# A change to a kernel

A Trainium2 kernel in raw Bass. Each change is traced through the code before it is run; then its result is given, and at the end why.

## The inputs

From the reference program:

~~~python
kernel_name = 'mk_adj_preln_d1_adj_r2_b7f4cd'
_drawn_inputs = setup_inputs
def setup_inputs(seed: int=0):
    np.random.seed(seed)
    _w = jnp.asarray
    def _rec_inputs():
        import jax
        import jax.numpy as jnp
        _gk = jax.random.key(seed)
        x = -0.0005207 + 1.001 * jax.random.normal(jax.random.fold_in(_gk, 1), (4096, 128), jnp.float32)
        _a = jax.random.bernoulli(jax.random.fold_in(_gk, 2), 0.00195312, (4096, 4096))
        _a = jnp.logical_or(_a, jnp.swapaxes(_a, -1, -2))
        _a = jnp.logical_or(_a, jnp.eye(4096, dtype=bool))
        _af = _a.astype(jnp.float32)
        adj = _af
        return (x, adj)
    x, adj = _rec_inputs()
    def _L0_gnn_setup():
        import jax, jax.numpy as jnp
        import numpy as np
        N = 4096
        EMB = 128
        EDGE_P = 0.004
        LN_EPS = 1e-05
        def _layernorm(h, g, b):
            mu = jnp.mean(h, axis=-1, keepdims=True)
            var = jnp.mean(jnp.square(h - mu), axis=-1, keepdims=True)
            return (h - mu) * jax.lax.rsqrt(var + LN_EPS) * g + b
        key = jax.random.key(seed)
        ks = jax.random.split(key, 10)
        x = jax.random.normal(ks[0], (N, EMB), dtype=jnp.float32)
        adj = (jax.random.uniform(ks[1], (N, N)) < EDGE_P).astype(jnp.float32)
        adj = jnp.fill_diagonal(adj, 1.0, inplace=False)
        s = 1.0 / np.sqrt(EMB)
        W1 = jax.random.normal(ks[2], (EMB, EMB), dtype=jnp.float32) * s
        b1 = jax.random.normal(ks[3], (EMB,), dtype=jnp.float32) * s
        W2 = jax.random.normal(ks[4], (EMB, EMB), dtype=jnp.float32) * s
        b2 = jax.random.normal(ks[5], (EMB,), dtype=jnp.float32) * s
        W3 = jax.random.normal(ks[6], (EMB, EMB), dtype=jnp.float32) * s
        b3 = jax.random.normal(ks[7], (EMB,), dtype=jnp.float32) * s
        ones = jnp.ones((EMB,), jnp.float32)
        zeros = jnp.zeros((EMB,), jnp.float32)
        return {'x': x, 'adj': adj, 'W1': W1, 'b1': b1, 'W2': W2, 'b2': b2, 'W3': W3, 'b3': b3, 'g1': ones, 'be1': zeros, 'g2': ones, 'be2': zeros, 'g3': ones, 'be3': zeros}
    _L0_gnn_all = _L0_gnn_setup()
    _L0_gnn_in = {k: v for k, v in _L0_gnn_all.items() if k in ('W1', 'b1', 'W2', 'b2', 'W3', 'b3', 'g1', 'be1', 'g2', 'be2', 'g3', 'be3')}
    del _L0_gnn_all
    return {'x': x, 'adj': adj, 'L0_gnn_W1': _L0_gnn_in['W1'], 'L0_gnn_b1': _L0_gnn_in['b1'], 'L0_gnn_W2': _L0_gnn_in['W2'], 'L0_gnn_b2': _L0_gnn_in['b2'], 'L0_gnn_W3': _L0_gnn_in['W3'], 'L0_gnn_b3': _L0_gnn_in['b3'], 'L0_gnn_g1': _L0_gnn_in['g1'], 'L0_gnn_be1': _L0_gnn_in['be1'], 'L0_gnn_g2': _L0_gnn_in['g2'], 'L0_gnn_be2': _L0_gnn_in['be2'], 'L0_gnn_g3': _L0_gnn_in['g3'], 'L0_gnn_be3': _L0_gnn_in['be3']}
def setup_inputs(seed=0):
    import zlib
    import numpy as np
    out = dict(_drawn_inputs(seed))
    spreads = {'L0_gnn_g1': (1.0, 0.2),
     'L0_gnn_be1': (0.0, 0.1),
     'L0_gnn_g2': (1.0, 0.2),
     'L0_gnn_be2': (0.0, 0.1),
     'L0_gnn_g3': (1.0, 0.2),
     'L0_gnn_be3': (0.0, 0.1)}
    factors = {}
    for name, (base, spread) in spreads.items():
        noise = np.random.default_rng([zlib.crc32(name.encode()), seed]).standard_normal(out[name].shape)
        drawn = base * np.exp(spread * noise) if base else spread * noise
        out[name] = jnp.asarray(drawn.astype(out[name].dtype))
    for name, factor in factors.items():
        out[name] = (out[name] * factor).astype(out[name].dtype)
    return out
~~~

## The kernel

This version passes the check below. Parts that the changes do not touch are left out, as marked.

~~~python
from contextlib import ExitStack
import concourse.bass as bass
from concourse import mybir
# ... lines 4 to 10 stand in the diff
AX = mybir.AxisListType
P = 128
N = 4096
E = 128
T = N // P
CW = 512
NC = N // CW
TC = CW // P
# ... lines 19 to 44 stand in the diff
LAST = 2 * NC
PACE, N_LAG, H_LAG = 12, 29, 33
# ... lines 47 to 50 left out
BACK_AT = []
# ... lines 52 to 56 left out
RUNS = [[0]]
for _q in range(1, LAST):
# ... lines 59 to 72 stand in the diff
    return i * len(STEPS[stage]) + (1 + T * sum(len(STEPS[s]) for s in range(stage)))
def after(stage, i, step):
    return tile_begins(stage, i) + (STEPS[stage].index(step) + 1)
def general_sync(nc, sp, m):
# ... lines 77 to 84 stand in the diff
                sp.wait_ge(m.step, after(stage, i, "result"))
                sp.dma_start(m.out[bass.ts(i, P), :], m.result[:, :]).then_inc(m.stored, 16)
    sp.wait_ge(m.stored, 16 * T)
def general_tensor(nc, pe, m):
# ... lines 89 to 95 stand in the diff
                last.then_inc(m.step, 1)
                pe.wait_ge(m.step, after(stage, i, "rowT_copied"))
# ... lines 98 to 107 left out
def general_scalar(nc, act, m):
    for stage in range(LAYERS + 1):
        with act.Fori(0, T) as i:
            if stage:
# ... lines 112 to 114 left out
                last.then_inc(m.step, 1)
            if stage < LAYERS:
                act.wait_ge(m.step, after(stage, i, "n_transposed"))
                nc.scalar.activation(m.nT[:, :], m.bank[1][:, 0:P], ACT.Copy).then_inc(m.step, 1)
# ... lines 119 to 124 stand in the diff
            nc.gpsimd.tensor_tensor(m.rstd[:, :], m.var[:, :], m.mhalf[:, 0:1], ALU.pow).then_inc(m.step, 1)
def general_vector(nc, dve, m):
    def carry():
        nc.vector.memset(m.carrier[:, :], 0.0)
    nc.vector.memset(m.eps[:, :], EPS).then_inc(m.step, 1)
    for stage in range(LAYERS + 1):
        with dve.Fori(0, T) as i:
            def then(ins, step):
                ins.then_inc(m.step, 1)
                dve.wait_ge(m.step, after(stage, i, step))
            if stage:
                dve.wait_ge(m.step, after(stage, i, "summed"))
                carry()
                then(nc.vector.tensor_copy(m.dinv_i[:, :], m.dinv[:, bass.ds(i, 1)]), "dinv_fetched")
                carry()
                then(nc.vector.tensor_copy(m.res_i[:, :], m.res[:, bass.ds(i, 1), :]), "residual_fetched")
                then(nc.vector.tensor_scalar(m.y[:, :], m.bank[0][:, 0:E], m.dinv_i[:, :], 0.0, ALU.mult, ALU.max),
                     "scaled")
# ... lines 143 to 151 stand in the diff
            then(nc.vector.bn_aggr(m.mv[:, :], m.st[:, :]), "moments")
            dve.wait_ge(m.step, after(stage, i, "rstd"))
# ... lines 154 to 171 left out
                then(nc.vector.tensor_tensor(m.result[:, :], m.n[:, :], m.xt[:, :], ALU.add), "result")
def build(nc, x, adj, w, b, g, be, out):
    x_v = x.rearrange("(t p) e -> p t e", p=P)
    out_v = out.rearrange("(t p) e -> p t e", p=P)
    adj_v = adj.rearrange("(t p) n -> t p n", p=P)
    ctx = ExitStack()
    with ctx:
        def sb(name, shape, dt):
            return ctx.enter_context(nc.sbuf_tensor(name, shape, dt))
# ... lines 181 to 200 stand in the diff
        dinv_out = sb("dinv_out", [P, T], FP32)
        mhalf = sb("mhalf", [P, TC], FP32)
        ones = sb("ones", [P, 1], FP32)
# ... lines 204 to 207 left out
        st = sb("st", [P, TC, 6], FP32)
        mv = sb("mv", [P, 2, TC, 2], FP32)
        vare = sb("vare", [P, 2, TC], FP32)
        rstd = sb("rstd", [P, 2, TC], FP32)
# ... lines 212 to 225 stand in the diff
            return ap.rearrange("p (t e) -> p t e", e=E)
        x_in = [sem(f"x_in{i}") for i in range(XPARTS)]
        params_in = sem("params_in")
        x_again = sem("x_again")
        slot_in = [sem(f"slot_in{i}") for i in range(SLOTS)]
        ident_0 = sem("ident_0")
        ident_ok = sem("ident_ok")
# ... lines 233 to 238 stand in the diff
        stat0 = sem("stat0")
# ... lines 240 to 253 stand in the diff
        y_ok = sem("y_ok")
# ... lines 255 to 262 left out
        nT_ok = sem("nT_ok")
        h_ps = sem("h_ps")
        h_ok = sem("h_ok")
        hi_ok = sem("hi_ok")
        lo_ok = sem("lo_ok")
        xb_ok = sem("xb_ok")
        ev_step = sem("ev_step")
        ev_ps = sem("ev_ps")
        clean_ok = sem("clean_ok")
        out_done = sem("out_done")
        class General:
# ... lines 274 to 290 stand in the diff
        m.row_in = sem("general_row_in")
        m.x_in = sem("general_x_in")
        m.stored = sem("general_stored")
        def unless_clean(eng):
            eng.wait_ge(clean_ok, 1)
            verdict = eng.alloc_register()
            eng.reg_load(verdict, clean[0:1, 0:1])
            return eng.If_eq(verdict, 0)
# ... lines 299 to 314 stand in the diff
                sp.dma_start(out_v[:, t0:t0 + nt, :], nres[:, t0:t0 + nt, :]).then_inc(out_done, 16)
            sp.wait_ge(out_done, 16 * (len(ITEMS) - LAST))
# ... lines 317 to 319 left out
        def _(pool):
            steps = [0]
            def chain(ins):
                steps[0] += 1
                ins.then_inc(pool_step, 1)
# ... lines 325 to 330 stand in the diff
                                    base=0, pattern=[[-1, P]], channel_multiplier=1).then_inc(ident_ok, 1)
            pool.wait_ge(ident_ok, 1)
            def rstd_of_x(i):
                pool.wait_ge(mv0_ok, i + 1)
                chain(nc.gpsimd.tensor_scalar(var0[:, :], mv0[:, :, 1], EPS, None, ALU.add))
                nc.gpsimd.tensor_tensor(rstd0[:, i * TC:(i + 1) * TC], var0[:, :], mhalf[:, :],
                                        ALU.pow).then_inc(rstd0_ok, 1)
            rstd_of_x(0)
# ... lines 339 to 345 stand in the diff
                                        ALU.mult).then_inc(dinv_ok, 1)
            nc.gpsimd.tensor_scalar(dinv_out[:, :], dinv[:, :], 1.0 / HS_SCALE, None, ALU.mult).then_inc(dout_ok, 1)
            def shift(q):
                l, _, t0, nt = ITEMS[q]
                pool.wait_ge(zg_ok, q + 1)
                nc.gpsimd.tensor_tensor(nres[:, t0:t0 + nt, :], tiles(yb[:, q % 2, :])[:, 0:nt, :],
                                        be_bc[:, l:l + 1, :].to_broadcast([P, nt, E]), ALU.add).then_inc(n_ok, 1)
# ... lines 353 to 358 stand in the diff
                pool.wait_ge(mv_ok, q + 1)
# ... lines 360 to 373 left out
        def _(act):
            tx = T // XPARTS
            for i in range(XPARTS):
                act.dma_start(x_sb[:, i * tx:(i + 1) * tx, :], x_v[:, i * tx:(i + 1) * tx, :]).then_inc(x_in[i], 16)
                if i == 0:
                    for l in range(LAYERS):
                        act.dma_start(w_sb[:, l, :], w[l]).then_inc(params_in, 16)
                        act.dma_start(b_bc[:, l, :], b[l].partition_broadcast(P)).then_inc(params_in, 16)
# ... lines 382 to 427 stand in the diff
            def standardise(q):
                act.wait_ge(rstd_ok, q + 1)
                y = tiles(yb[:, q % 2, :])
                for t in range(TC):
                    last = nc.scalar.activation(y[:, t, :], y[:, t, :], ACT.Identity, bias=nmr[:, q % 2, t:t + 1],
                                                scale=rstd[:, q % 2, t:t + 1])
# ... lines 434 to 448 stand in the diff
                ahead = 2 if run[0] == 0 else 1
                for q in run[:ahead]:
# ... lines 451 to 466 left out
                general_scalar(nc, act, m)
# ... lines 468 to 482 stand in the diff
                for t in range(TC):
# ... lines 484 to 492 left out
                for t in range(TC):
# ... lines 494 to 535 stand in the diff
                l, bk, t0, nt = ITEMS[q]
# ... lines 537 to 560 left out
            def gain(q):
                l, _, _, nt = ITEMS[q]
# ... lines 563 to 565 left out
            def result(q):
                _, _, t0, nt = ITEMS[q]
# ... lines 568 to 576 left out
                nc.vector.tensor_tensor(nres[:, t0:t0 + nt, :], y[:, 0:nt, :], xb[:, t0:t0 + nt, :],
                                        ALU.add).then_inc(n_ok, 1)
# ... lines 579 to 585 stand in the diff
                hs = hs_of[l + 1]
                dve.wait_ge(h_ok, q + 1)
                dve.wait_ge(hi_ok, q + 1)
# ... lines 589 to 600 stand in the diff
                    if q - 2 in run:
                        bias(q - 2)
                    if q - 1 in run:
# ... lines 604 to 668 stand in the diff
                for t in range(nt):
# ... lines 670 to 672 left out
            def transpose_n(q):
                _, bk, t0, nt = ITEMS[q]
# ... lines 675 to 678 left out
            def project(q):
# ... lines 680 to 710 stand in the diff
                accumulate(qs, k)
                for _ in qs:
                    g += 1
# ... lines 714 to 723 stand in the diff
                pe.wait_ge(lo_ok, e + 1)
# ... lines 725 to 727 left out
                if e < WIDE:
# ... lines 729 to 734 stand in the diff
                if k % TC == 0:
# ... lines 736 to 747 stand in the diff
                    products([q], k)
# ... lines 749 to 769 left out
~~~

## The check

Each version is built for the chip and then run in the instruction-level simulator with its race detector on. The run must end, and the outputs must be finite and agree with the reference within bounds. A version can fail by a data race, a semaphore race, a deadlock, NaN or inf, wrong values, a read of memory that it has not written, or a refusal by the build. The simulator fills memory that was never written with NaN and refuses most reads of bytes that still belong to an earlier tile.

## Change 1, to the kernel above

~~~diff
--- before.py
+++ after.py
@@ -4,7 +4,6 @@
 FP32 = mybir.dt.float32
 FP16 = mybir.dt.float16
 FP8 = mybir.dt.float8e4
-FP8W = mybir.dt.float8e5
 I32 = mybir.dt.int32
 ALU = mybir.AluOpType
 ACT = mybir.ActivationFunctionType
@@ -19,26 +18,32 @@
 LAYERS = 3
 EPS = 1e-5
 HS_SCALE = 4096.0
+ACT_SHARE = ("act", "dve", "act", "dve", "act")
 UNIT = 2048
-UPB = N // UNIT
-UNITS = T * UPB
 SLOTS = 4
+UPPER = [(k, c, min(UNIT, N - c)) for k in range(T) for c in range(k * P, N, UNIT)]
+UPPER_OF = [[u for u, (kk, _, _) in enumerate(UPPER) if kk == k] for k in range(T)]
+LUNIT = 1024
+LSLOTS = 2
+LOWER = [(k, c, min(LUNIT, k * P - c)) for k in range(T) for c in range(0, k * P, LUNIT)]
+PARTS = 16
 NA = 6
-PRO_BANK, SYM_BANK = 6, 7
 XPARTS = 4
-DIGITS = 8
-GROUPS = []
-_used = DIGITS + 1
+USES, USES_OF = [("xT", 0, 0, "act"), ("h1", 0, 0, "dve")], []
+_mirrors = 0
 for _k in range(T):
-    _need = _k // TC + 1
-    if _used + _need > DIGITS:
-        GROUPS.append([])
-        _used = 0
-    GROUPS[-1].append((_k, _used))
-    _used += _need
-GROUP_ENDS = {g[-1][0]: n for n, g in enumerate(GROUPS)}
-GROUP_STARTS = {g[0][0]: n for n, g in enumerate(GROUPS)}
-FIRST_DIGIT = {k: d for g in GROUPS for k, d in g}
+    _first = len(USES)
+    for _j in range(0, _k, TC):
+        USES.append(("mirror", _j, min(TC, _k - _j), ACT_SHARE[_mirrors % len(ACT_SHARE)]))
+        _mirrors += 1
+    if _k // TC + 1 < NC:
+        if _k % TC == 1:
+            USES.insert(_first, ("xT", _k // TC + 1, 0, "act"))
+        if _k % TC == 2:
+            USES.insert(_first, ("h1", _k // TC + 1, 0, "dve"))
+    USES_OF.append(list(range(_first, len(USES))))
+def reads(engine, use):
+    return sum(u[3] == engine for u in USES[:use + 1])
 ITEMS = [(l, c, c * TC, TC) for l in range(LAYERS) for c in range(NC)]
 _l, _c, _t, _n = ITEMS.pop()
 ITEMS += [(_l, _c, _t, _n // 2), (_l, _c - 2, _t + _n // 2, _n // 2)]
@@ -59,14 +64,16 @@
     if BACK_AT[_q] > BACK_AT[_q - 1] + H_LAG:
         RUNS.append([])
     RUNS[-1].append(_q)
-EV_EXACT = 0
-EV_SYM = EV_EXACT + UNITS
-EV_LO = EV_SYM + len(GROUPS)
+EV_UPPER = 0
+EV_LOWER = EV_UPPER + len(UPPER)
+EV_DIAG = EV_LOWER + len(LOWER)
+EV_LO = EV_DIAG + NC
 EV_END = EV_LO + LAYERS * T
+VERIFY_STEP, VERIFY_RUN, VERIFY_LAST = 1, [18, 4, 4, 2], 7
 _NORM = ["y", "stats", "moments", "variance", "rstd", "centred"]
 _NEXT = ["n_transposed", "nT_copied", "projected", "h", "h_kept", "h_scaled", "hs_stored"]
 _LAYER = ["row_transposed", "rowT_copied", "summed", "dinv_fetched", "residual_fetched", "scaled"]
-STEPS = ([["dinv_fetched"] + _NORM + ["n"] + _NEXT]
+STEPS = ([["row_summed", "dinv_found", "dinv_kept"] + _NORM + ["n"] + _NEXT]
          + [_LAYER + _NORM + ["gained", "n"] + _NEXT] * (LAYERS - 1)
          + [_LAYER + _NORM + ["gained", "n", "result"]])
 def tile_begins(stage, i):
@@ -77,8 +84,7 @@
     for stage in range(LAYERS + 1):
         with sp.Fori(0, T) as i:
             sp.wait_ge(m.step, tile_begins(stage, i))
-            if stage:
-                sp.dma_start(m.row[:, :], m.adj[bass.ts(i, P), :]).then_inc(m.row_in, 16)
+            sp.dma_start(m.row[:, :], m.adj[bass.ts(i, P), :]).then_inc(m.row_in, 16)
             if stage in (0, LAYERS):
                 sp.dma_start(m.xt[:, :], m.x[bass.ts(i, P), :]).then_inc(m.x_in, 16)
             if stage == LAYERS:
@@ -89,7 +95,7 @@
     for stage in range(LAYERS + 1):
         with pe.Fori(0, T) as i:
             if stage:
-                pe.wait_ge(m.row_in, (i + (stage - 1) * T + 1) * 16)
+                pe.wait_ge(m.row_in, (i + (stage * T + 1)) * 16)
                 for k in range(T):
                     last = nc.tensor.transpose(m.bank[k // TC][:, (k % TC) * P:(k % TC + 1) * P],
                                                m.row[:, k * P:(k + 1) * P], m.ident[:, :])
@@ -119,6 +125,9 @@
 def general_pool(nc, pool, m):
     for stage in range(LAYERS + 1):
         with pool.Fori(0, T) as i:
+            if stage == 0:
+                pool.wait_ge(m.step, after(stage, i, "row_summed"))
+                nc.gpsimd.tensor_tensor(m.dinv_i[:, :], m.rowsum_i[:, :], m.mhalf[:, 0:1], ALU.pow).then_inc(m.step, 1)
             pool.wait_ge(m.step, after(stage, i, "moments"))
             nc.gpsimd.tensor_tensor(m.var[:, :], m.mv[:, 1:2], m.eps[:, :], ALU.add).then_inc(m.step, 1)
             pool.wait_ge(m.step, after(stage, i, "variance"))
@@ -143,9 +152,12 @@
                 then(nc.vector.tensor_tensor(m.y[:, :], m.y[:, :], m.res_i[:, :], ALU.add), "y")
             else:
                 dve.wait_ge(m.x_in, (i + 1) * 16)
+                dve.wait_ge(m.row_in, (i + 1) * 16)
                 dve.wait_ge(m.step, tile_begins(stage, i))
+                then(nc.vector.tensor_reduce(m.rowsum_i[:, :], m.row[:, :], AX.X, ALU.add), "row_summed")
+                dve.wait_ge(m.step, after(stage, i, "dinv_found"))
                 carry()
-                then(nc.vector.tensor_copy(m.dinv_i[:, :], m.dinv[:, bass.ds(i, 1)]), "dinv_fetched")
+                then(nc.vector.tensor_copy(m.dinv[:, bass.ds(i, 1)], m.dinv_i[:, :]), "dinv_kept")
                 then(nc.vector.tensor_copy(m.y[:, :], m.xt[:, :]), "y")
             then(nc.vector.bn_stats(m.st[:, :], m.y[:, :]), "stats")
             carry()
@@ -181,20 +193,17 @@
         def sem(name):
             return ctx.enter_context(nc.semaphore(name))
         adj8 = sb("adj8", [P, T, N], FP8)
-        stage = sb("stage", [P, SLOTS * UNIT], FP32)
+        room = sb("room", [P, SLOTS * UNIT + UNIT // 2], FP32)
         nres = sb("nres", [P, T, E], FP32)
         hs_a = sb("hs_a", [P, T, 2, E], FP16)
         ident = sb("ident", [P, P], FP32)
-        wplus = sb("wplus", [P, DIGITS, P], FP8W)
-        wminus = sb("wminus", [P, DIGITS, P], FP8W)
-        zeros = sb("zeros", [P, P], FP8W)
+        ident8 = sb("ident8", [P, P], FP8)
         w_sb = sb("w_sb", [P, LAYERS, E], FP32)
         b_bc = sb("b_bc", [P, LAYERS, E], FP32)
         g_bc = sb("g_bc", [P, LAYERS, E], FP32)
         be_bc = sb("be_bc", [P, LAYERS, E], FP32)
-        junk = sb("junk", [P, 2, UNIT], FP8)
         evidence = sb("evidence", [P, EV_END], FP32)
-        rs_part = sb("rs_part", [P, T, UPB], FP32)
+        rs_part = sb("rs_part", [P, T, PARTS], FP32)
         rowsum = sb("rowsum", [P, T], FP32)
         dinv = sb("dinv", [P, T], FP32)
         dinv_in = sb("dinv_in", [P, T], FP32)
@@ -212,14 +221,24 @@
         nmean = sb("nmean", [P, 2, TC], FP32)
         nmr = sb("nmr", [P, 2, TC], FP32)
         ev_sum = sb("ev_sum", [P, 1], FP32)
+        tick = sb("tick", [P, 1], FP32)
         clean = sb("clean", [1, 1], I32)
         x_sb = adj8[:, T - 4:T, :].rearrange("p a n -> p (a n)").bitcast(FP32).rearrange("p (t e) -> p t e", e=E)
         xT = adj8[:, T - 5:T - 4, :].rearrange("p a n -> p (a n)").bitcast(FP32).rearrange("p (s n) -> p s n", n=CW)
-        hs_b = stage[:, 0:N].bitcast(FP16).rearrange("p (t h e) -> p t h e", h=2, e=E)
-        xb = stage[:, 0:N].rearrange("p (t e) -> p t e", e=E)
-        def epi(n):
-            return stage[:, N + 2 * n * CW:N + 2 * (n + 1) * CW].rearrange("p (s n) -> p s n", n=CW)
-        reluT, nT, yb, hb = epi(0), epi(1), epi(2), epi(3)
+        stage = room[:, 0:SLOTS * UNIT].rearrange("p (s n) -> p s n", n=UNIT)
+        junk = room[:, SLOTS * UNIT:].bitcast(FP8).rearrange("p (s n) -> p s n", n=UNIT)
+        hs_b = room[:, 0:N].bitcast(FP16).rearrange("p (t h e) -> p t h e", h=2, e=E)
+        xb = room[:, 0:N].rearrange("p (t e) -> p t e", e=E)
+        def tiles_of(t):
+            return t[:, :].rearrange("p (t e) -> p t e", e=E)
+        def slots(first, n, width):
+            return room[:, first:first + n * width].rearrange("p (s n) -> p s n", n=width)
+        reluT = slots(N, 2, CW)
+        yb = slots(N + 2 * CW, 2, CW)
+        nT = slots(N + 4 * CW, 1, CW)
+        hb = slots(N + 5 * CW, 1, CW)
+        lstage = slots(N + 6 * CW, LSLOTS, LUNIT)
+        diag_out = tiles_of(sb("diag_out", [P, CW], FP8))
         hs_of = [hs_a, hs_b, hs_a]
         bank = [ctx.enter_context(nc.psum_tensor(f"bank{i}", [P, CW], FP32)) for i in range(NC)]
         def tiles(ap):
@@ -233,6 +252,13 @@
         const_ok = sem("const_ok")
         converted = sem("converted")
         checked = sem("checked")
+        lslot_in = [sem(f"lslot_in{i}") for i in range(LSLOTS)]
+        verified = sem("verified")
+        spare_filled = sem("spare_filled")
+        read_by = {"act": sem("spare_read_act"), "dve": sem("spare_read_dve")}
+        parts_zero = sem("parts_zero")
+        diag_ps = sem("diag_ps")
+        diag_ok = sem("diag_ok")
         pool_step = sem("pool_step")
         dinv_ok = sem("dinv_ok")
         dout_ok = sem("dout_ok")
@@ -240,14 +266,10 @@
         mv0_ok = sem("mv0_ok")
         rstd0_ok = sem("rstd0_ok")
         relu0_ok = sem("relu0_ok")
-        xT_ps = sem("xT_ps")
         xT_ok = sem("xT_ok")
-        h1_ps = sem("h1_ps")
         h1_ok = sem("h1_ok")
         hi1_ok = sem("hi1_ok")
         lo1_ok = sem("lo1_ok")
-        sym_ps = sem("sym_ps")
-        sym_read = sem("sym_read")
         acc_done = sem("acc_done")
         relu_ok = sem("relu_ok")
         back_ps = sem("back_ps")
@@ -274,17 +296,17 @@
             pass
         m = General()
         taken = [0]
-        def room(cols):
+        def place(cols):
             first = taken[0]
             taken[0] += cols
             return adj8[:, :, :].rearrange("p t n -> p (t n)").bitcast(FP32)[:, first:taken[0]]
         m.x, m.adj, m.out = x, adj, out
-        m.row = room(N)
-        m.rowT = room(N).rearrange("p (t n) -> p t n", n=P)
-        m.hs = [room(N).rearrange("p (t n) -> p t n", n=E) for _ in range(2)]
-        m.xt, m.y, m.res_i, m.n, m.nT, m.h, m.result = (room(E) for _ in range(7))
-        m.dinv_i, m.var, m.rstd, m.eps, m.carrier = (room(1) for _ in range(5))
-        m.st, m.mv = room(6), room(2)
+        m.row = place(N)
+        m.rowT = place(N).rearrange("p (t n) -> p t n", n=P)
+        m.hs = [place(N).rearrange("p (t n) -> p t n", n=E) for _ in range(2)]
+        m.xt, m.y, m.res_i, m.n, m.nT, m.h, m.result = (place(E) for _ in range(7))
+        m.dinv_i, m.rowsum_i, m.var, m.rstd, m.eps, m.carrier = (place(1) for _ in range(6))
+        m.st, m.mv = place(6), place(2)
         m.res, m.dinv, m.ident, m.mhalf = nres, dinv, ident, mhalf
         m.w, m.b, m.g, m.be, m.bank, m.tiles = w_sb, b_bc, g_bc, be_bc, bank, tiles
         m.step = sem("general_step")
@@ -299,16 +321,20 @@
         block = ctx.enter_context(nc.Block())
         @block.sync
         def _(sp):
-            for u in range(UNITS):
-                s = u % SLOTS
+            for u, (k, c0, width) in enumerate(UPPER):
                 if u >= SLOTS:
                     sp.wait_ge(converted, u - SLOTS + 1)
                     sp.wait_ge(checked, u - SLOTS + 1)
-                c0 = (u % UPB) * UNIT
-                sp.dma_start(stage[:, s * UNIT:(s + 1) * UNIT],
-                             adj_v[u // UPB, :, c0:c0 + UNIT]).then_inc(slot_in[s], 16)
-            sp.wait_ge(acc_done, 2 * NC)
-            sp.dma_start(xb, x_v).then_inc(x_again, 16)
+                sp.dma_start(stage[:, u % SLOTS, 0:width],
+                             adj_v[k, :, c0:c0 + width]).then_inc(slot_in[u % SLOTS], 16)
+            for v, (k, c0, width) in enumerate(LOWER):
+                if v == 0:
+                    sp.wait_ge(converted, len(UPPER))
+                    sp.wait_ge(checked, len(UPPER))
+                if v >= LSLOTS:
+                    sp.wait_ge(verified, v - LSLOTS + 1)
+                sp.dma_start(lstage[:, v % LSLOTS, 0:width],
+                             adj_v[k, :, c0:c0 + width]).then_inc(lslot_in[v % LSLOTS], 16)
             for q in range(LAST, len(ITEMS)):
                 _, _, t0, nt = ITEMS[q]
                 sp.wait_ge(n_ok, q + 1)
@@ -325,6 +351,7 @@
                 pool.wait_ge(pool_step, steps[0])
             nc.gpsimd.memset(ident[:, :], 0.0).then_inc(ident_0, 1)
             nc.gpsimd.memset(mhalf[:, :], -0.5)
+            nc.gpsimd.memset(rs_part[:, :, :], 0.0).then_inc(parts_zero, 1)
             nc.gpsimd.memset(ones[:, :], 1.0)
             pool.wait_ge(ident_0, 1)
             nc.gpsimd.affine_select(out=ident[:, :], in_=ident[:, :], compare_op=ALU.not_equal, fill=1.0,
@@ -339,7 +366,15 @@
             for k in range(T):
                 if k % TC == 0 and k // TC + 1 < NC:
                     rstd_of_x(k // TC + 1)
-                pool.wait_ge(converted, UPB * (k + 1))
+                pool.wait_ge(converted, UPPER_OF[k][-1] + 1)
+                if k:
+                    for engine in ("act", "dve"):
+                        pool.wait_ge(read_by[engine], reads(engine, USES_OF[k][-1]))
+                width = PARTS // 2
+                while width > 1:
+                    chain(nc.gpsimd.tensor_tensor(rs_part[:, k, 0:width], rs_part[:, k, 0:width],
+                                                  rs_part[:, k, width:2 * width], ALU.add))
+                    width //= 2
                 chain(nc.gpsimd.tensor_tensor(rowsum[:, k:k + 1], rs_part[:, k, 0:1], rs_part[:, k, 1:2], ALU.add))
                 chain(nc.gpsimd.tensor_tensor(dinv[:, k:k + 1], rowsum[:, k:k + 1], mhalf[:, 0:1], ALU.pow))
                 nc.gpsimd.tensor_scalar(dinv_in[:, k:k + 1], dinv[:, k:k + 1], HS_SCALE, None,
@@ -353,6 +388,8 @@
             for q in range(len(ITEMS)):
                 l, _, _, nt = ITEMS[q]
                 if q == LAST:
+                    pool.wait_ge(acc_done, LAST)
+                    pool.dma_start(xb, x_v).then_inc(x_again, 16)
                     pool.wait_ge(x_again, 16)
                     nc.gpsimd.tensor_tensor(xb, xb, be_bc[:, LAYERS - 1:LAYERS, :].to_broadcast([P, T, E]),
                                             ALU.add).then_inc(xb_ok, 1)
@@ -382,46 +419,52 @@
                         act.dma_start(g_bc[:, l, :], g[l].partition_broadcast(P)).then_inc(params_in, 16)
                         act.dma_start(be_bc[:, l, :], be[l].partition_broadcast(P)).then_inc(params_in, 16)
             def convert(u):
-                s, k, c0 = u % SLOTS, u // UPB, (u % UPB) * UNIT
-                act.wait_ge(slot_in[s], 16 * (u // SLOTS + 1))
-                if k == T - 5:
-                    act.wait_ge(h1_ps, NC)
-                if k == T - 4:
-                    act.wait_ge(xT_ps, NC)
-                nc.scalar.activation(adj8[:, k, c0:c0 + UNIT], stage[:, s * UNIT:(s + 1) * UNIT], ACT.Copy,
-                                     accum_out=rs_part[:, k, u % UPB:u % UPB + 1],
+                k, c0, width = UPPER[u]
+                act.wait_ge(slot_in[u % SLOTS], 16 * (u // SLOTS + 1))
+                nc.scalar.activation(adj8[:, k, c0:c0 + width], stage[:, u % SLOTS, 0:width], ACT.Copy,
+                                     accum_out=rs_part[:, k, u - UPPER_OF[k][0]:u - UPPER_OF[k][0] + 1],
                                      saturate=False).then_inc(converted, 1)
-            def copy_xT(i):
-                act.wait_ge(xT_ps, i + 1)
-                if i >= 2:
-                    act.wait_ge(h1_ps, i - 1)
-                nc.scalar.activation(xT[:, i % 2, :], bank[PRO_BANK][:, :], ACT.Copy).then_inc(xT_ok, 1)
+            def read_spare(use, k):
+                kind, i, n, engine = USES[use]
+                if engine != "act":
+                    return
+                act.wait_ge(spare_filled, use + 1)
+                src = bank[NA + use % 2]
+                if kind == "xT":
+                    if i >= 2:
+                        act.wait_ge(h1_ok, i - 1)
+                    nc.scalar.activation(xT[:, i % 2, :], src[:, :], ACT.Copy).then_inc(read_by["act"], 1)
+                else:
+                    nc.scalar.activation(adj8[:, k, i * P:(i + n) * P], src[:, 0:n * P], ACT.Copy,
+                                         accum_out=rs_part[:, k, 2 + i // TC:3 + i // TC],
+                                         saturate=False).then_inc(read_by["act"], 1)
             def high_1(k):
                 act.wait_ge(dinv_ok, k + 1)
                 act.wait_ge(h1_ok, k // TC + 1)
                 nc.scalar.activation(hs_a[:, k, 0, :], nres[:, k, :], ACT.Copy,
                                      scale=dinv_in[:, k:k + 1]).then_inc(hi1_ok, 1)
-            def read_sym(n):
-                act.wait_ge(sym_ps, n + 1)
-                nc.scalar.activation(bank[SYM_BANK][:, :], bank[SYM_BANK][:, :], ACT.Abs,
-                                     accum_out=evidence[:, EV_SYM + n:EV_SYM + n + 1]).then_inc(sym_read, 1)
-            copy_xT(0)
+            act.wait_ge(parts_zero, 1)
+            read_spare(0, 0)
             for k in range(T):
-                convert(UPB * k)
+                if k == T - 5:
+                    act.wait_ge(h1_ok, NC)
+                uses, units = USES_OF[k], UPPER_OF[k]
+                half = (len(uses) + 1) // 2
+                convert(units[0])
+                for use in uses[:half]:
+                    read_spare(use, k)
                 if k:
                     high_1(k - 1)
-                convert(UPB * k + 1)
-                if k % TC == 1 and k // TC + 1 < NC:
-                    copy_xT(k // TC + 1)
-                if k and k - 1 in GROUP_ENDS:
-                    read_sym(GROUP_ENDS[k - 1])
+                for u in units[1:]:
+                    convert(u)
+                for use in uses[half:]:
+                    read_spare(use, k)
             high_1(T - 1)
-            read_sym(len(GROUPS) - 1)
             def relu_out(q):
                 _, bk, _, nt = ITEMS[q]
                 act.wait_ge(acc_done, q + 1)
                 if q == 0:
-                    act.wait_ge(checked, UNITS)
+                    act.wait_ge(checked, len(UPPER))
                 if q >= 2:
                     act.wait_ge(back_ps, q - 1)
                 nc.scalar.activation(reluT[:, q % 2, 0:nt * P], bank[bk][:, 0:nt * P], ACT.Relu).then_inc(relu_ok, 1)
@@ -434,15 +477,15 @@
                 last.then_inc(z_ok, 1)
             def copy_nT(q):
                 act.wait_ge(nT_ps, q + 1)
-                if q >= 2:
-                    act.wait_ge(h_ps, q - 1)
-                nc.scalar.activation(nT[:, q % 2, :], bank[ITEMS[q][1]][:, :], ACT.Copy).then_inc(nT_ok, 1)
+                if q:
+                    act.wait_ge(h_ps, q)
+                nc.scalar.activation(nT[:, 0, :], bank[ITEMS[q][1]][:, :], ACT.Copy).then_inc(nT_ok, 1)
             def high(q):
                 l, _, t0, nt = ITEMS[q]
                 act.wait_ge(h_ok, q + 1)
                 for t in range(nt):
                     k = t0 + t
-                    last = nc.scalar.activation(hs_of[l + 1][:, k, 0, :], tiles(hb[:, q % 2, :])[:, t, :], ACT.Copy,
+                    last = nc.scalar.activation(hs_of[l + 1][:, k, 0, :], tiles(hb[:, 0, :])[:, t, :], ACT.Copy,
                                                 scale=dinv_in[:, k:k + 1])
                 last.then_inc(hi_ok, 1)
             for run in RUNS:
@@ -468,15 +511,36 @@
         @block.vector
         def _(dve):
             def check(u):
-                s = u % SLOTS
-                dve.wait_ge(slot_in[s], 16 * (u // SLOTS + 1))
+                _, _, width = UPPER[u]
+                dve.wait_ge(slot_in[u % SLOTS], 16 * (u // SLOTS + 1))
                 if u >= 2:
                     dve.wait_ge(checked, u - 1)
-                src = stage[:, s * UNIT:(s + 1) * UNIT]
-                nc.vector.scalar_tensor_tensor(out=junk[:, u % 2, :], in0=src, scalar=1.0, in1=src,
+                src = stage[:, u % SLOTS, 0:width]
+                nc.vector.scalar_tensor_tensor(out=junk[:, u % 2, 0:width], in0=src, scalar=1.0, in1=src,
                                                op0=ALU.is_equal, op1=ALU.not_equal,
-                                               accum_out=evidence[:, EV_EXACT + u:EV_EXACT + u + 1],
+                                               accum_out=evidence[:, EV_UPPER + u:EV_UPPER + u + 1],
                                                saturate=False).then_inc(checked, 1)
+            verifies = [0]
+            def verify(n):
+                for v in range(verifies[0], min(verifies[0] + n, len(LOWER))):
+                    k, c0, width = LOWER[v]
+                    dve.wait_ge(lslot_in[v % LSLOTS], 16 * (v // LSLOTS + 1))
+                    src = lstage[:, v % LSLOTS, 0:width]
+                    nc.vector.scalar_tensor_tensor(out=src, in0=src, scalar=1.0, in1=adj8[:, k, c0:c0 + width],
+                                                   op0=ALU.mult, op1=ALU.not_equal,
+                                                   accum_out=evidence[:, EV_LOWER + v:EV_LOWER + v + 1]
+                                                   ).then_inc(verified, 1)
+                verifies[0] = min(verifies[0] + n, len(LOWER))
+            def verify_diagonal(d):
+                dve.wait_ge(diag_ps, d + 1)
+                if d:
+                    dve.wait_ge(diag_ok, d)
+                first = d * TC * (T + 1)
+                own = adj8[:, :, :].rearrange("p t (s n) -> p (t s) n", n=P)[:, first:first + (TC - 1) * (T + 1) + 1:T + 1, :]
+                nc.vector.scalar_tensor_tensor(out=diag_out, in0=tiles(bank[NC - 2 + d % 2][:, :]), scalar=1.0, in1=own,
+                                               op0=ALU.mult, op1=ALU.not_equal,
+                                               accum_out=evidence[:, EV_DIAG + d:EV_DIAG + d + 1],
+                                               saturate=False).then_inc(diag_ok, 1)
             def norm_x(i):
                 if i % (NC // XPARTS) == 0:
                     dve.wait_ge(x_in[i // (NC // XPARTS)], 16)
@@ -494,42 +558,55 @@
                     xt = x_sb[:, i * TC + t, :]
                     last = nc.vector.tensor_scalar(xt, xt, mv0[:, t, 0:1], 0.0, ALU.subtract, ALU.max)
                 last.then_inc(relu0_ok, 1)
-            def h_1(i):
-                dve.wait_ge(h1_ps, i + 1)
+            def h_1(i, src):
                 dve.wait_ge(rstd0_ok, i + 1)
                 for t in range(TC):
                     k = i * TC + t
-                    last = nc.vector.scalar_tensor_tensor(out=nres[:, k, :], in0=tiles(bank[PRO_BANK][:, :])[:, t, :],
+                    last = nc.vector.scalar_tensor_tensor(out=nres[:, k, :], in0=tiles(src)[:, t, :],
                                                           scalar=rstd0[:, k:k + 1], in1=b_bc[:, 0, :],
                                                           op0=ALU.mult, op1=ALU.add)
                 last.then_inc(h1_ok, 1)
+            def read_spare(use, k):
+                kind, i, n, engine = USES[use]
+                if engine != "dve":
+                    return
+                dve.wait_ge(spare_filled, use + 1)
+                src = bank[NA + use % 2]
+                if kind == "h1":
+                    h_1(i, src[:, :])
+                    dve.wait_ge(h1_ok, i + 1)
+                    nc.vector.memset(tick[:, :], 0.0).then_inc(read_by["dve"], 1)
+                else:
+                    nc.vector.tensor_scalar(adj8[:, k, i * P:(i + n) * P], src[:, 0:n * P], 0.0, 0.0, ALU.add, ALU.add,
+                                            accum_out=rs_part[:, k, 2 + i // TC:3 + i // TC],
+                                            saturate=False).then_inc(read_by["dve"], 1)
             def low_1(k):
                 dve.wait_ge(hi1_ok, k + 1)
                 nc.vector.scalar_tensor_tensor(out=hs_a[:, k, 1, :], in0=nres[:, k, :], scalar=dinv_in[:, k:k + 1],
                                                in1=hs_a[:, k, 0, :], op0=ALU.mult, op1=ALU.subtract,
                                                accum_out=evidence[:, EV_LO + k:EV_LO + k + 1]).then_inc(lo1_ok, 1)
             dve.wait_ge(ident_ok, 1)
-            nc.vector.memset(zeros[:, :], 0.0)
-            for d in range(DIGITS):
-                nc.vector.tensor_scalar(wplus[:, d, :], ident[:, :], float(4 ** d), None, ALU.mult, saturate=False)
-                last = nc.vector.tensor_scalar(wminus[:, d, :], ident[:, :], -float(4 ** d), None, ALU.mult,
-                                               saturate=False)
-            last.then_inc(const_ok, 1)
-            check(0)
-            check(1)
+            nc.vector.tensor_copy(ident8[:, :], ident[:, :], saturate=False).then_inc(const_ok, 1)
+            dve.wait_ge(parts_zero, 1)
             norm_x(0)
+            dve.wait_ge(params_in, 16 * 4 * LAYERS)
+            read_spare(1, 0)
             for k in range(T):
+                if k == T - 5:
+                    dve.wait_ge(read_by["act"], reads("act", USES_OF[k][0] - 1))
+                uses, units = USES_OF[k], UPPER_OF[k]
+                half = (len(uses) + 1) // 2
+                check(units[0])
+                for use in uses[:half]:
+                    read_spare(use, k)
                 if k:
-                    check(UPB * k)
                     low_1(k - 1)
-                    check(UPB * k + 1)
-                else:
-                    dve.wait_ge(params_in, 16 * 4 * LAYERS)
-                    h_1(0)
+                for u in units[1:]:
+                    check(u)
+                for use in uses[half:]:
+                    read_spare(use, k)
                 if k % TC == 0 and k // TC + 1 < NC:
                     norm_x(k // TC + 1)
-                if k % TC == 2 and k // TC + 1 < NC:
-                    h_1(k // TC + 1)
             low_1(T - 1)
             dve.wait_ge(dout_ok, 1)
             def residual(q):
@@ -579,7 +656,9 @@
             def bias(q):
                 l, bk, _, nt = ITEMS[q]
                 dve.wait_ge(h_ps, q + 1)
-                nc.vector.tensor_tensor(tiles(hb[:, q % 2, :]), tiles(bank[bk][:, :]),
+                if q:
+                    dve.wait_ge(lo_ok, q)
+                nc.vector.tensor_tensor(tiles(hb[:, 0, :]), tiles(bank[bk][:, :]),
                                         b_bc[:, l + 1:l + 2, :].to_broadcast([P, nt, E]), ALU.add).then_inc(h_ok, 1)
             def low(q):
                 l, _, t0, nt = ITEMS[q]
@@ -589,12 +668,12 @@
                 for t in range(nt):
                     k = t0 + t
                     ev = EV_LO + (l + 1) * T + k
-                    last = nc.vector.scalar_tensor_tensor(out=hs[:, k, 1, :], in0=tiles(hb[:, q % 2, :])[:, t, :],
+                    last = nc.vector.scalar_tensor_tensor(out=hs[:, k, 1, :], in0=tiles(hb[:, 0, :])[:, t, :],
                                                           scalar=dinv_in[:, k:k + 1], in1=hs[:, k, 0, :],
                                                           op0=ALU.mult, op1=ALU.subtract,
                                                           accum_out=evidence[:, ev:ev + 1])
                 last.then_inc(lo_ok, 1)
-            for run in RUNS:
+            for n, run in enumerate(RUNS):
                 for q in range(run[0], run[-1] + 3):
                     if q in run:
                         residual(q)
@@ -604,65 +683,75 @@
                         gain(q - 1)
                     if q - 2 in run:
                         low(q - 2)
-            dve.wait_ge(lo_ok, LAST)
-            dve.wait_ge(sym_read, len(GROUPS))
-            nc.vector.tensor_scalar(evidence[:, EV_LO:EV_END], evidence[:, EV_LO:EV_END], 0.0, None,
-                                    ALU.mult).then_inc(ev_step, 1)
-            dve.wait_ge(ev_step, 1)
-            nc.vector.tensor_reduce(ev_sum[:, :], evidence[:, :], AX.X, ALU.add).then_inc(ev_step, 1)
+                    verify(VERIFY_STEP)
+                    if NC <= q < NC + NC // 2:
+                        verify_diagonal(2 * (q - NC))
+                        verify_diagonal(2 * (q - NC) + 1)
+                verify(VERIFY_RUN[n])
             for q in range(LAST, len(ITEMS)):
                 residual(q)
                 result(q)
-                if q == LAST + 2:
+                verify(VERIFY_LAST)
+                if q == len(ITEMS) - 4:
+                    verify(len(LOWER))
+                    dve.wait_ge(verified, len(LOWER))
+                    dve.wait_ge(lo_ok, LAST)
+                    dve.wait_ge(diag_ok, NC)
+                    nc.vector.tensor_scalar(evidence[:, EV_LO:EV_END], evidence[:, EV_LO:EV_END], 0.0, None,
+                                            ALU.mult).then_inc(ev_step, 1)
+                    dve.wait_ge(ev_step, 1)
+                    nc.vector.tensor_reduce(ev_sum[:, :], evidence[:, :], AX.X, ALU.add).then_inc(ev_step, 1)
+                if q == len(ITEMS) - 3:
                     dve.wait_ge(ev_ps, 1)
-                    nc.vector.tensor_scalar(clean[:, :], bank[NC - 1][0:1, 0:1], 0.0, None,
-                                            ALU.is_equal).then_inc(clean_ok, 1)
+                    nc.vector.tensor_scalar(clean[:, :], bank[0][0:1, 0:1], 0.0, None, ALU.is_equal).then_inc(clean_ok, 1)
             with unless_clean(dve):
                 dve.wait_ge(out_done, 16 * (len(ITEMS) - LAST))
                 general_vector(nc, dve, m)
         @block.tensor
         def _(pe):
-            def transpose_x(i):
-                pe.wait_ge(relu0_ok, i + 1)
-                if i:
-                    pe.wait_ge(h1_ok, i)
-                for t in range(TC):
-                    last = nc.tensor.transpose(bank[PRO_BANK][:, t * P:(t + 1) * P], x_sb[:, i * TC + t, :], ident[:, :])
-                last.then_inc(xT_ps, 1)
-            def project_x(i):
-                pe.wait_ge(xT_ok, i + 1)
-                for t in range(TC):
-                    last = nc.tensor.matmul(bank[PRO_BANK][:, t * E:(t + 1) * E], xT[:, i % 2, t * P:(t + 1) * P],
-                                            w_sb[:, 0, :], start=True, stop=True)
-                last.then_inc(h1_ps, 1)
-            def symmetry(k):
-                pe.wait_ge(converted, UPB * (k + 1))
-                if k in GROUP_STARTS:
-                    if GROUP_STARTS[k]:
-                        pe.wait_ge(sym_read, GROUP_STARTS[k])
-                    nc.tensor.matmul(bank[SYM_BANK][:, :], zeros[:, :], adj8[:, 0, 0:CW],
-                                     start=True, stop=False)
-                for j0 in range(0, k + 1, TC):
-                    d = FIRST_DIGIT[k] + j0 // TC
-                    j1 = min(j0 + TC, k + 1)
-                    for j in range(j0, j1):
-                        nc.tensor.matmul(bank[SYM_BANK][:, (j - j0) * P:(j - j0 + 1) * P],
-                                         adj8[:, j, k * P:(k + 1) * P], wplus[:, d, :], start=False, stop=False)
-                    last = nc.tensor.matmul(bank[SYM_BANK][:, 0:(j1 - j0) * P], wminus[:, d, :],
-                                            adj8[:, k, j0 * P:j1 * P], start=False,
-                                            stop=(k in GROUP_ENDS and j1 == k + 1))
-                if k in GROUP_ENDS:
-                    last.then_inc(sym_ps, 1)
+            def fill_spare(use, k):
+                kind, i, n, _ = USES[use]
+                if use >= 2:
+                    engine = USES[use - 2][3]
+                    pe.wait_ge(read_by[engine], reads(engine, use - 2))
+                dst = bank[NA + use % 2]
+                if kind == "xT":
+                    pe.wait_ge(relu0_ok, i + 1)
+                    for t in range(TC):
+                        last = nc.tensor.transpose(dst[:, t * P:(t + 1) * P], x_sb[:, i * TC + t, :], ident[:, :])
+                elif kind == "h1":
+                    xT_use = USES.index(("xT", i, 0, "act"))
+                    pe.wait_ge(read_by["act"], reads("act", xT_use))
+                    for t in range(TC):
+                        last = nc.tensor.matmul(dst[:, t * E:(t + 1) * E], xT[:, i % 2, t * P:(t + 1) * P],
+                                                w_sb[:, 0, :], start=True, stop=True)
+                else:
+                    pe.wait_ge(converted, UPPER_OF[i + n - 1][-1] + 1)
+                    for t in range(n):
+                        last = nc.tensor.matmul(dst[:, t * P:(t + 1) * P], adj8[:, i + t, k * P:(k + 1) * P],
+                                                ident8[:, :], start=True, stop=True)
+                last.then_inc(spare_filled, 1)
+            def product(q, k, part):
+                l, bk, t0, nt = ITEMS[q]
+                last = nc.tensor.matmul(bank[bk][:, 0:nt * P], hs_of[l][:, k, part, :],
+                                        adj8[:, k, t0 * P:(t0 + nt) * P],
+                                        start=(k == 0 and part == 0), stop=(k == T - 1 and part == 1))
+                if k == T - 1 and part == 1:
+                    last.then_inc(acc_done, 1)
             def accumulate(qs, k):
-                hs = hs_of[ITEMS[qs[0]][0]]
                 for part in range(2):
                     for q in qs:
-                        _, bk, t0, nt = ITEMS[q]
-                        last = nc.tensor.matmul(bank[bk][:, 0:nt * P], hs[:, k, part, :],
-                                                adj8[:, k, t0 * P:(t0 + nt) * P],
-                                                start=(k == 0 and part == 0), stop=(k == T - 1 and part == 1))
-                        if k == T - 1 and part == 1:
-                            last.then_inc(acc_done, 1)
+                        product(q, k, part)
+            def diagonal(d):
+                if d == 0:
+                    pe.wait_ge(lo_ok, NC)
+                if d >= 2:
+                    pe.wait_ge(diag_ok, d - 1)
+                for t in range(TC):
+                    k = d * TC + t
+                    last = nc.tensor.matmul(bank[NC - 2 + d % 2][:, t * P:(t + 1) * P], adj8[:, k, k * P:(k + 1) * P],
+                                            ident8[:, :], start=True, stop=True)
+                last.then_inc(diag_ps, 1)
             def back(q):
                 _, bk, _, nt = ITEMS[q]
                 pe.wait_ge(relu_ok, q + 1)
@@ -680,31 +769,38 @@
                 l, bk, _, nt = ITEMS[q]
                 pe.wait_ge(nT_ok, q + 1)
                 for t in range(nt):
-                    last = nc.tensor.matmul(bank[bk][:, t * E:(t + 1) * E], nT[:, q % 2, t * P:(t + 1) * P],
+                    last = nc.tensor.matmul(bank[bk][:, t * E:(t + 1) * E], nT[:, 0, t * P:(t + 1) * P],
                                             w_sb[:, l + 1, :], start=True, stop=True)
                 last.then_inc(h_ps, 1)
             pe.wait_ge(ident_ok, 1)
-            transpose_x(0)
+            fill_spare(0, 0)
             pe.wait_ge(params_in, 16 * 4 * LAYERS)
-            project_x(0)
+            fill_spare(1, 0)
             pe.wait_ge(const_ok, 1)
-            for k in range(T):
-                if k:
-                    pe.wait_ge(lo1_ok, k)
-                    accumulate(range(NA), k - 1)
-                if k % TC == 1 and k // TC + 1 < NC:
-                    transpose_x(k // TC + 1)
-                symmetry(k)
-                if k % TC == 1 and k // TC + 1 < NC:
-                    project_x(k // TC + 1)
-            pe.wait_ge(lo1_ok, T)
-            accumulate(range(NA), T - 1)
+            for k in range(T + 2):
+                uses = USES_OF[k] if k < T else []
+                if k < 2:
+                    for use in uses:
+                        fill_spare(use, k)
+                    continue
+                pe.wait_ge(lo1_ok, k - 1)
+                slots_at = [n * 2 * NA // max(1, len(uses)) for n in range(len(uses))]
+                n_mm = 0
+                for part in range(2):
+                    for q in range(NA):
+                        for use, at in zip(uses, slots_at):
+                            if at == n_mm:
+                                fill_spare(use, k)
+                        product(q, k - 2, part)
+                        n_mm += 1
             due = {}
             for q in range(len(ITEMS) - 1):
                 due.setdefault(BACK_AT[q], []).append((back, q))
                 if q < LAST:
                     due.setdefault(BACK_AT[q] + N_LAG, []).append((transpose_n, q))
                     due.setdefault(BACK_AT[q] + H_LAG, []).append((project, q))
+            for d in range(NC):
+                due.setdefault(BACK_AT[NC + d // 2] + 1, []).append((diagonal, d))
             g = 0
             def products(qs, k):
                 nonlocal g
@@ -714,10 +810,9 @@
                     for step, q in due.pop(g, ()):
                         step(q)
             for q in range(NA, NC):
-                if q == PRO_BANK:
-                    pe.wait_ge(h1_ok, NC)
-                if q == SYM_BANK:
-                    pe.wait_ge(sym_read, len(GROUPS))
+                if q == NA:
+                    for engine in ("act", "dve"):
+                        pe.wait_ge(read_by[engine], reads(engine, len(USES)))
                 for k in range(T):
                     products([q], k)
             for e in range(NC):
@@ -729,6 +824,8 @@
                     for k in range((e + 1) * TC):
                         products([NC + e], k)
             for q in range(NC + WIDE, LAST):
+                if ITEMS[q][1] == NC - 2:
+                    pe.wait_ge(diag_ok, NC)
                 for k in range(T):
                     products([q], k)
             for k in range(T):
@@ -736,12 +833,10 @@
                     pe.wait_ge(lo_ok, NC + k // TC + 1)
                 products([LAST, LAST + 1], k)
             for q in range(LAST + 2, len(ITEMS)):
-                if q == LAST + 3:
+                if q == len(ITEMS) - 2:
                     pe.wait_ge(ev_step, 2)
-                    nc.tensor.matmul(bank[NC - 1][0:1, 0:1], ev_sum[:, :], ones[:, :], start=True,
+                    nc.tensor.matmul(bank[0][0:1, 0:1], ev_sum[:, :], ones[:, :], start=True,
                                      stop=True).then_inc(ev_ps, 1)
-                if ITEMS[q][1] == NC - 1:
-                    pe.wait_ge(clean_ok, 1)
                 if q == len(ITEMS) - 1:
                     pe.wait_ge(y_ok, q - 2)
                 for k in range(T):
~~~

### Trace

1. Hunks in order.
- Constants: `FP8W` and the digit groups go. `UPPER`, `LOWER`, `USES`, `USES_OF` and `reads` come in, with evidence ranges `EV_UPPER/LOWER/DIAG` and `VERIFY_*`.
- General path: stage 0 loads `m.row` and computes `dinv` through "row_summed", "dinv_found", "dinv_kept". The `row_in` count moves by T.
- Buffers: `room` [P, 9216] FP32 holds `stage`, `junk`, `hs_b`, `xb`, `reluT`, `yb`, `nT`, `hb`, `lstage`. `ident8`, `tick` and `diag_out` are new, and `rs_part` gets 16 parts.
- Semaphores: `lslot_in`, `verified`, `spare_filled`, `read_by`, `parts_zero`, `diag_ps`, `diag_ok` come in; `xT_ps`, `h1_ps`, `sym_*` go.
- SP: upper units, then lower units. The `xb` load moves to the Pool queue.
- Pool: zeroes `rs_part` and folds the parts.
- ACT and DVE: both read spare banks 6 and 7. `nT` and `hb` become single buffers.
- DVE: `verify` and `verify_diagonal` are added in the run loop, and the final verdict moves.
- PE: `fill_spare`, `product` and `diagonal` are added, prologue products lag by two rows, and the verdict uses bank 0.

2. Do the pieces of `room` overlap wrongly? `hs_b` takes floats 0..4095, `reluT` 4096..5119, `yb` 5120..6143, `nT` 6144..6655, `hb` 6656..7167, `lstage` 7168..9215. `junk` takes 8192..9215, which is 4096 bytes for two 2048-byte FP8 slots. `lstage` covers `junk` and half of slot 3, and its first DMA waits for `converted` and `checked` at `len(UPPER)`. `relu_out(0)` waits on `checked` too. These close.

3. Do the row sums count once? Row 0 has two units (0 and 2048) and row 31 has one of 128 columns, so upper parts use columns 0 and 1. Mirrors use `2 + i // TC`, at most 9. The fold adds widths 8, 4 and 2, then columns 0 and 1. ACT and DVE wait on `parts_zero`, and Pool's fold follows `converted` and both `read_by` counts. Closed.

4. Can the spare banks deadlock? Use 0 is xT 0 (ACT), use 1 is h1 0 (DVE), and k=1 adds xT 1 and mirror (0,1). PE refills a bank only after `reads(engine, use - 2)`. Both readers split the row's uses at the same index, so a first-half read never needs a second-half one. At k=16, PE waits `lo1_ok` 15, which `low_1(14)` gives in DVE row 15. That needs `high_1(14)` and the Pool sum of row 14, whose reads are finished. At k=33 it waits 32, given by the final `low_1(31)`. The prologue advances.

5. Are mirrored values sound? For k=31, j=28, n=3, PE reads rows 28..30 at columns 31*128 and up. All are upper blocks, covered by `converted, UPPER_OF[30][-1] + 1`. `ident8` is written before `const_ok`, which PE awaits before the first mirror. Rows 27..31 alias `xT` and `x_sb`. ACT waits `h1_ok` 8 at k=27, and DVE waits for the earlier ACT reads. Closed.

6. Single `nT` and `hb`: `copy_nT(q)` waits `h_ps` q, the projection of q-1. `bias(q)` waits `lo_ok` q, and `low(q - 1)` had itself waited for `hi_ok` q. DVE reaches `bias(q)` one trip after `low(q - 1)`. Closed.

7. Lower verification: SP reuses a slot after `verified, v - LSLOTS + 1`, and each slot has its own semaphore. `verify` on DVE follows `low_1(31)`, which transitively follows every mirror write. The DMA needs no later DVE step. Closed.

8. Diagonal on PE. `due.setdefault(BACK_AT[NC + d // 2] + 1, [])` issues `diagonal(0)` after `BACK_AT[8]`. Its first line is `if d == 0: pe.wait_ge(lo_ok, NC)`, that is `lo_ok` 8. `low` increments `lo_ok` once per item through `last.then_inc(lo_ok, 1)`, so 8 requires `low(7)`. `diag_ps` reaches 1 only from this diagonal's last matmul.

9. Diagonal on DVE. The loop is `for q in range(run[0], run[-1] + 3)`, and its body has `if NC <= q < NC + NC // 2: verify_diagonal(2 * (q - NC))` with no `q in run` guard. Where is `low(7)`? It is called as `low(q - 2)`, at q=9. The run holding item 7 must pass q=8 before q=9, wherever the runs are cut.
- If item 7 ends its run, the range is up to 9 inclusive. At q=8 it calls `bias(6)`, `gain(7)`, `low(6)`, `verify`, then `verify_diagonal(0)`.
- If item 8 shares the run, the same trip calls `residual(8)` first and `verify_diagonal(0)` at its end.
`verify_diagonal(0)` begins `dve.wait_ge(diag_ps, 1)`. `lo_ok` is then at most 7.

10. Could anything else break that cycle? DVE waits for `diag_ps` 1, from PE's `diagonal(0)`. PE's `diagonal(0)` waits for `lo_ok` 8, from DVE's `low(7)`, which stands later on the blocked DVE stream. PE is held even earlier: the layer-1 loop waits `lo_ok, e + 1`, which is 8 for e=7, before item 8 can finish. The omitted `BACK_AT` lines cannot help, since `diagonal(0)` carries the wait itself. No instruction outside PE's `diagonal` increments `diag_ps`, and `diagonal(0)` is the first of its calls. Control reaches this loop on every input, before the verdict. The cycle is certain.

11. Remaining places. If item 8 opens a later run, its trip q=8 would call `verify_diagonal(0)` a second time and over-count `diag_ok`, but execution does not get there. `diag_ok, NC` before bank 6 depends on `BACK_AT`, whose lines are left out. The Pool load of `xb` waits `acc_done, LAST`, so all `hs_b` readers are done. The general `row_in` count at stage 1, i=0 is (T+1)*16, agreeing with the T loads of stage 0.

12. The prologue and buffer aliases close. The first fault met is the DVE trip at q=8, where the diagonal check is waited for before `low(7)` while PE's diagonal needs `low(7)`. It occurs on every schedule, with no data race or bad read found ahead of it. The forecast is a deadlock between the Vector and Tensor engines.

Verdict before the run: it deadlocks (chance of passing: 4 in 100).

### Result

The version deadlocked.

~~~text
DeadlockException: Deadlock detected!
simulate(): machine quiescent with 45 timeline(s) still parked — deadlock:
  core 0 I-1025: parked on SemWait { wait: SyncWait { sync_type: semaphore, id: 140, ant_name: Some("mv_ok"), wait_mode: sem_ge_imm, wait_value: Some(9), wait_reg: None }, receive_overhead_ns: 8 }
  core 0 I-1751: parked on SemWait { wait: SyncWait { sync_type: semaphore, id: 149, ant_name: Some("h_ok"), wait_mode: sem_ge_imm, wait_value: Some(8), wait_reg: None }, receive_overhead_ns: 8 }
  core 0 I-211: parked on SemWait { wait: SyncWait { sync_type: semaphore, id: 117, ant_name: Some("verified"), wait_mode: sem_ge_imm, wait_value: Some(10), wait_reg: None }, receive_overhead_ns: 0 }
  core 0 I-2751: parked on SemWait { wait: SyncWait { sync_type: semaphore, id: 122, ant_name: Some("diag_ps"), wait_mode: sem_ge_imm, wait_value: Some(1), wait_reg: None }, receive_overhead_ns: 7 }
  core 0 I-5512: parked on SemWait { wait: SyncWait { sync_type: semaphore, id: 151, ant_name: Some("lo_ok"), wait_mode: sem_ge_imm, wait_value: Some(8), wait_reg: None }, receive_overhead_ns: 29 }
[cut]
~~~

## Trying a fix

Steps 8 to 10 found this: `diag_ps` 1 is the Vector engine's wait, `lo_ok` 8 the Tensor engine's; the message is cut. The verify trips must belong to the run holding q, which lets the draining trips reach `low(7)` and removes step 11's repeated calls too.

~~~diff
--- before.py
+++ after.py
@@ -685,5 +685,5 @@
                         low(q - 2)
                     verify(VERIFY_STEP)
-                    if NC <= q < NC + NC // 2:
+                    if q in run and NC <= q < NC + NC // 2:
                         verify_diagonal(2 * (q - NC))
                         verify_diagonal(2 * (q - NC) + 1)
~~~

If item 8 opens a new run, trips 8 and 9 of the old run now drain through `low(7)`, and each diagonal is verified once, in order. If item 8 shared item 7's run, the guard would not help. The main remaining risk is `diag_ok` 8 before item 14: it needs the diagonals, and `project(9)` for trip 11, issued earlier, which rests on left-out `BACK_AT` and `WIDE` lines. A pass is more likely than not. Chance of passing: 66 in 100.

The patched version passed the check.

The run confirms that the added `q in run` removes the deadlock; it was not run on a chip. The patch cures the fault: each diagonal is still verified, once, and nothing of the change is given up. "must belong" is too strong, since a later unguarded trip could also follow `low(7)`. That item 8 opens a run rested on left-out lines, as did the forecast's fear about `diag_ok` 8; the pass fits the first.

## Why change 1 failed

The deciding rule comes from the code: a wait must not precede, on its own stream, work that its increment depends on. Before the change, every call in the run loop was guarded by membership of its item, so a drain trip finished old items and began nothing for a new one. The chip would hang as well; the Trainium skill's page on debugging hangs lists an unsatisfiable set of semaphore waits as a cause.

The trace in hindsight. The forecast was right. Steps 8 to 10 decided it, and they hold.

Step 9 left the run boundary open, since the lines that fill `BACK_AT`, by which the runs are cut, were left out. The parked wait for `mv_ok` 9 and the working repair together indicate that item 8 opens a later run. Step 11's second fault, `verify_diagonal(0)` called twice, then stood in the failing version behind the deadlock. The patched version lacks it, because q=8 counts only in item 8's own run. Step 11's remark on `diag_ok, NC` before bank 6 rested on omitted `BACK_AT` lines; the passing run met no deadlock there.

To carry over. When a cross-engine wait is added to a pipelined loop with drain trips, check which trips reach it, the drain trips of an earlier run included. Then check that on none of them anything that its increment needs is issued later on the waiting engine's own stream.
